# A change to a kernel

A Trainium2 kernel in Tile. Each change is traced through the code before it is run; then its result is given, and at the end why.

## The inputs

The reference program's inputs, by name, type and shape:

~~~text
x: float32 [16, 128, 1024]
ctx_4096: float32 [16, 128, 1024]
L0_xattn_Wq: float32 [1024, 1024]
L0_xattn_bq: float32 [1024]
L0_xattn_Wk: float32 [1024, 256]
L0_xattn_bk: float32 [256]
L0_xattn_Wv: float32 [1024, 256]
L0_xattn_bv: float32 [256]
L0_xattn_Wo: float32 [1024, 1024]
L0_xattn_bo: float32 [1024]
L0_ffn_kernel: bool [1024, 1024]
L0_ffn_scale: float32 []
~~~

## The kernel

This version passes the check below.

~~~python
import math
from contextlib import ExitStack
import concourse.bass as bass
import concourse.tile as tile
from concourse import mybir
from concourse.masks import make_identity
from concourse._compat import with_exitstack
FP = mybir.dt.float32
FR = mybir.dt.float32r
U8 = mybir.dt.uint8
AF = mybir.ActivationFunctionType
ALU = mybir.AluOpType
AX = mybir.AxisListType
PSUM = bass.MemoryType.PSUM
P = 128
EPS = 1e-5
FRACTION_EXC = 0.8
class Stream:
    def __init__(self):
        self.queue, self.events, self.now, self.n = [], [], 0.0, 0
    def add(self, *gens):
        self.queue.extend(gens)
    def later(self, us, fn):
        self.n += 1
        self.events.append((self.now + us, self.n, fn))
    def due(self):
        while self.events and min(self.events)[0] <= self.now:
            event = min(self.events)
            self.events.remove(event)
            self.now += event[2]() or 0.0
    def drain(self):
        while self.queue:
            self.due()
            try:
                self.now += next(self.queue[0])
            except StopIteration:
                self.queue.pop(0)
        while self.events:
            event = min(self.events)
            self.events.remove(event)
            self.now += event[2]() or 0.0
def mixed(dense, light):
    for us in dense:
        yield us
        yield next(light, 0.0)
    yield from light
@with_exitstack
def kernel_body(
    ctx: ExitStack,
    tc: tile.TileContext,
    x: bass.AP,
    key_value: bass.AP,
    Wq: bass.AP,
    bq: bass.AP,
    Wk: bass.AP,
    bk: bass.AP,
    Wv: bass.AP,
    bv: bass.AP,
    Wo: bass.AP,
    bo: bass.AP,
    ffn_w: bass.AP,
    ffn_scale: bass.AP,
    out: bass.AP,
):
    nc = tc.nc
    B, S, D = x.shape
    KV = Wk.shape[1]
    F = ffn_w.shape[1]
    HD = 32
    NG = D // KV
    NI = P // HD
    NA = KV // P
    NC = D // P
    GB = 2
    T = GB * S
    HALF = 512
    assert S == P and F == D and NG == NI and NC == NA * NG
    n_exc = round(D * FRACTION_EXC)
    w_inh = -FRACTION_EXC / (1.0 - FRACTION_EXC)
    scale = 1.0 / math.sqrt(HD)
    const = ctx.enter_context(tc.tile_pool(name="const", bufs=1))
    work = ctx.enter_context(tc.tile_pool(name="work", bufs=1))
    small = ctx.enter_context(tc.tile_pool(name="small", bufs=4))
    ps_mm = ctx.enter_context(tc.tile_pool(name="ps_mm", bufs=2, space=PSUM))
    ps_tp = ctx.enter_context(tc.tile_pool(name="ps_tp", bufs=2, space=PSUM))
    ps_sc = ctx.enter_context(tc.tile_pool(name="ps_sc", bufs=4, space=PSUM))
    ident = const.tile([P, P], FP, name="ident")
    make_identity(nc, ident)
    minus_half = const.tile([P, 1], FP, name="minus_half")
    nc.gpsimd.memset(minus_half, -0.5)
    wk_sb = const.tile([P, NC, KV], FP, name="wk_sb")
    wv_sb = const.tile([P, NC, KV], FP, name="wv_sb")
    wq_sb = const.tile([P, NA, NC, HALF], FP, name="wq_sb")
    wo_sb = const.tile([P, NA, NG, D], FP, name="wo_sb")
    wf_sb = const.tile([P, NC, F], FR, name="wf_sb")
    bqT = const.tile([P, NA, NG], FP, name="bqT")
    bkT = const.tile([P, NA], FP, name="bkT")
    bv_b = const.tile([P, KV], FP, name="bv_b")
    bo_b = const.tile([P, D], FP, name="bo_b")
    fscale = const.tile([P, 1], FP, name="fscale")
    xs, xns, cs = {}, {}, {}
    def load_ctx(b):
        c_t = work.tile([P, D], FP, tag="ctx", name=f"ctx{b}", bufs=2)
        nc.sync.dma_start(out=c_t, in_=key_value[b])
        cs[b] = c_t
    def load_x(b):
        x_t = work.tile([P, D], FP, tag="xn", name=f"xn{b}", bufs=2)
        nc.sync.dma_start(out=x_t, in_=x[b])
        xns[b] = x_t
    def load_residual(b):
        x_t = work.tile([P, D], FP, tag="x", name=f"x{b}", bufs=3)
        nc.sync.dma_start(out=x_t, in_=x[b])
        xs[b] = x_t
        for k in range(4):
            cut = slice(k * D // 4, (k + 1) * D // 4)
            stream.later(
                6.0 + 4.0 * k,
                lambda cut=cut: nc.gpsimd.tensor_add(x_t[:, cut], x_t[:, cut], bo_b[:, cut]) and None,
            )
    load_ctx(0)
    nc.sync.dma_start(out=wk_sb, in_=Wk.rearrange("(c p) n -> p c n", p=P))
    load_ctx(1)
    nc.sync.dma_start(out=wv_sb, in_=Wv.rearrange("(c p) n -> p c n", p=P))
    load_x(0)
    load_x(1)
    nc.gpsimd.dma_start(out=bkT, in_=bk)
    nc.gpsimd.dma_start(out=bv_b, in_=bv.partition_broadcast(P))
    nc.gpsimd.dma_start(out=bqT, in_=bq.rearrange("p (a g) -> p a g", a=NA))
    nc.gpsimd.dma_start(out=bo_b, in_=bo.partition_broadcast(P))
    nc.gpsimd.dma_start(out=fscale, in_=ffn_scale.partition_broadcast(P))
    bqs = const.tile([P, NA, NG], FP, name="bqs")
    for a in range(NA):
        nc.sync.dma_start(
            out=wq_sb[:, a],
            in_=Wq.rearrange("(c p) n -> p c n", p=P)[:, :, a * HALF : (a + 1) * HALF],
        )
    for a in range(NA):
        nc.sync.dma_start(
            out=wo_sb[:, a], in_=Wo.rearrange("(a g p) n -> p a g n", g=NG, p=P)[:, a]
        )
    raws = []
    def load_ffn():
        fw = ffn_w.rearrange("(c p) n -> p c n", p=P)
        for h in range(2):
            raw = work.tile([P, NC // 2, F], U8, tag="x", name=f"raw{h}", bufs=3)
            nc.sync.dma_start(out=raw, in_=fw[:, h * NC // 2 : (h + 1) * NC // 2])
            raws.append(raw)
    def convert_ffn():
        row_w = const.tile([P, 1], FP, name="row_w")
        nc.gpsimd.memset(row_w, 1.0)
        nc.gpsimd.affine_select(
            out=row_w,
            in_=row_w,
            compare_op=ALU.is_ge,
            fill=w_inh,
            base=n_exc % P - 1,
            pattern=[[0, 1]],
            channel_multiplier=-1,
        )
        for c in range(NC):
            raw = raws[c // (NC // 2)][:, c % (NC // 2)]
            if (c + 1) * P <= n_exc:
                nc.gpsimd.tensor_copy(wf_sb[:, c], raw)
            elif c * P >= n_exc:
                nc.vector.tensor_scalar_mul(wf_sb[:, c], raw, w_inh)
            else:
                nc.vector.tensor_scalar_mul(wf_sb[:, c], raw, row_w)
    def half_stats(stats, src, k):
        nc.vector.bn_stats(stats[:, k], src[:, k * HALF : (k + 1) * HALF])
    def normalize(dst, src, stats, name):
        mv = small.tile([P, 2], FP, tag="mv", name=f"mv_{name}")
        nc.vector.bn_aggr(mv, stats)
        ve = small.tile([P, 1], FP, tag="ve", name=f"ve_{name}")
        nc.vector.tensor_scalar_add(ve, mv[:, 1:2], EPS)
        rstd = small.tile([P, 1], FP, tag="rstd", name=f"rs_{name}")
        nc.gpsimd.tensor_tensor(rstd, ve, minus_half, ALU.pow)
        nc.vector.tensor_scalar(dst, src, mv[:, 0:1], rstd, ALU.subtract, ALU.mult)
    def new_stats(name):
        return small.tile([P, D // HALF, 6], FP, tag="stats", name=f"st_{name}")
    def accumulate(mm, pairs):
        n = len(pairs)
        for k, (lhsT, rhs) in enumerate(pairs):
            nc.tensor.matmul(mm, lhsT=lhsT, rhs=rhs, start=k == 0, stop=k == n - 1)
            if k % 2 == 1 and k < n - 1:
                yield 2 * rhs.shape[-1] / 600
    cTs, xTs, kTs, vs, qTs = {}, {}, {}, {}, {}
    HC = NC // 2
    def turned(store, srcs, grp, h, name):
        tT = work.tile([P, HC, T], FP, tag="tT", name=f"{name}T{grp}_{h}", bufs=3)
        store[grp, h] = tT
        for j in range(GB):
            b = grp * GB + j
            src = srcs.pop(b) if h == 1 else srcs[b]
            tp = ps_tp.tile([P, HC, P], FP, tag="tp", name=f"tp_{name}{b}_{h}")
            for c in range(HC):
                at = (h * HC + c) * P
                nc.tensor.transpose(tp[:, c], src[:, at : at + P], ident)
            dst = tT[:, :, j * S : (j + 1) * S]
            if j == 0:
                nc.scalar.copy(dst, tp)
            else:
                nc.vector.tensor_copy(dst, tp)
            yield 0.45
    def prep_ctx(grp):
        for h in range(2):
            yield from turned(cTs, cs, grp, h, "c")
    def prep_x(grp, h):
        yield from turned(xTs, xns, grp, h, "x")
    def chunk(store, grp, c):
        return store[grp, c // HC][:, c % HC]
    def norm_x(b):
        stats = new_stats(f"a{b}")
        for k in range(D // HALF):
            half_stats(stats, xns[b], k)
        normalize(xns[b], xns[b], stats, f"a{b}")
    def prep_k(grp):
        kT = work.tile([P, NA, T], FP, tag="kT", name=f"kT{grp}", bufs=2)
        kTs[grp] = kT
        for a in range(NA):
            mm = ps_mm.tile([P, T], FP, tag="mm", name=f"k_{grp}_{a}")
            yield from accumulate(
                mm, [(wk_sb[:, c, a * P : (a + 1) * P], chunk(cTs, grp, c)) for c in range(NC)]
            )
            nc.scalar.activation(kT[:, a], mm, AF.Identity, bias=bkT[:, a : a + 1])
            yield 0.85
    def prep_v(grp):
        for j in range(GB):
            b = grp * GB + j
            v = work.tile([P, KV], FP, tag="v", name=f"v{b}", bufs=4)
            mm = ps_mm.tile([P, KV], FP, tag="mm", name=f"v_{b}")
            yield from accumulate(
                mm, [(chunk(cTs, grp, c)[:, j * S : (j + 1) * S], wv_sb[:, c]) for c in range(NC)]
            )
            nc.vector.tensor_add(v, mm, bv_b)
            vs[b] = v
            yield 0.85
    def prep_q(grp, a):
        qT = work.tile([P, NG, T], FP, tag="qT", name=f"qT{grp}_{a}", bufs=2)
        qTs[grp, a] = qT
        for g in range(NG):
            mm = ps_mm.tile([P, T], FP, tag="mm", name=f"q_{grp}_{a}_{g}")
            yield from accumulate(
                mm, [(wq_sb[:, a, c, g * P : (g + 1) * P], chunk(xTs, grp, c)) for c in range(NC)]
            )
            if g % 2 == 0:
                nc.scalar.activation(
                    qT[:, g], mm, AF.Identity, bias=bqs[:, a, g : g + 1], scale=scale
                )
            else:
                nc.vector.tensor_scalar(
                    qT[:, g], mm, scale, bqs[:, a, g : g + 1], ALU.mult, ALU.add
                )
            yield 0.85
    yTs = {}
    def scores(b, a):
        grp, cols = b // GB, slice(b % GB * S, (b % GB + 1) * S)
        qT, kT = qTs[grp, a], kTs[grp]
        tiles = [ps_sc.tile([P, NG, S], FP, tag="sc", name=f"sc_{b}_{a}_{i}") for i in range(NI)]
        for g in range(NG):
            for i in range(NI):
                rows = slice(i * HD, (i + 1) * HD)
                nc.tensor.matmul(
                    tiles[i][:, g],
                    lhsT=qT[rows, g, cols],
                    rhs=kT[rows, a, cols],
                    start=True,
                    stop=True,
                )
        return tiles
    def exponentials(b, a, i, tile_):
        n = f"{b}_{a}_{i}"
        negm = small.tile([P, NG], FP, tag="negm", name=f"negm_{n}")
        nc.vector.tensor_reduce(negm, tile_, AX.X, ALU.max, negate=True)
        p = work.tile([P, NG, S], FP, tag="p", name=f"p_{n}", bufs=4)
        total = small.tile([P, NG], FP, tag="total", name=f"total_{n}")
        for g in range(NG):
            nc.scalar.activation(
                p[:, g],
                tile_[:, g],
                AF.Exp,
                bias=negm[:, g : g + 1],
                accum_out=total[:, g : g + 1],
            )
        return p, total
    def divide(b, a, i, p, total):
        inv = small.tile([P, NG], FP, tag="inv", name=f"inv_{b}_{a}_{i}")
        nc.vector.reciprocal(inv, total)
        nc.vector.tensor_mul(p, p, inv.unsqueeze(2).to_broadcast([P, NG, S]))
    def turn(b, a, i, p):
        tp = ps_tp.tile([P, NG, S], FP, tag="tp", name=f"tpp_{b}_{a}_{i}")
        for g in range(NG):
            nc.tensor.transpose(tp[:, g], p[:, g], ident)
        pt = work.tile([P, NG, S], FP, tag="pt", name=f"pt_{b}_{a}_{i}", bufs=4)
        if i % 2 == 0:
            nc.scalar.copy(pt, tp)
        else:
            nc.vector.tensor_copy(pt, tp)
        return pt
    def weighted(b, a, pts):
        mm = ps_mm.tile([P, NG, S], FP, tag="mm", name=f"av_{b}_{a}")
        for i in range(NI):
            h = a * NI + i
            nc.tensor.matmul(
                mm[i * HD : (i + 1) * HD],
                lhsT=vs[b][:, h * HD : (h + 1) * HD],
                rhs=pts[i],
                start=True,
                stop=True,
            )
        if a == 0:
            yTs[b] = work.tile([P, NA, NG, S], FP, tag="yT", name=f"yT{b}", bufs=2)
        nc.vector.tensor_copy(yTs[b][:, a], mm)
    x2Ts, x2ns, x2stats = {}, {}, {}
    def out_proj(b, h):
        yT, x_t = yTs[b], xs[b]
        if h == 0:
            x2stats[b] = new_stats(f"f{b}")
        cut = slice(h * HALF, (h + 1) * HALF)
        mm = ps_mm.tile([P, HALF], FP, tag="mm", name=f"o_{b}_{h}")
        yield from accumulate(
            mm, [(yT[:, c // NG, c % NG], wo_sb[:, c // NG, c % NG, cut]) for c in range(NC)]
        )
        nc.vector.tensor_add(x_t[:, cut], mm, x_t[:, cut])
        stream.later(1.0, lambda: half_stats(x2stats[b], x_t, h) and None)
        if h == 1:
            x2n = work.tile([P, D], FP, tag="xn", name=f"x2n{b}", bufs=2)
            x2ns[b] = x2n
            stream.later(2.5, lambda: normalize(x2n, x_t, x2stats.pop(b), f"f{b}"))
        yield 1.7
    def ffn_transpose(b):
        hi = work.tile([P, NC, S], FR, tag="x2h", name=f"x2h{b}", bufs=1)
        lo = work.tile([P, NC, S], FR, tag="x2l", name=f"x2l{b}", bufs=1)
        src = x2ns.pop(b)
        x2Ts[b] = (lo, hi)
        for h in range(NC // 4):
            tp = ps_tp.tile([P, 4, P], FP, tag="tp", name=f"tp_f{b}_{h}")
            for j in range(4):
                c = 4 * h + j
                nc.tensor.transpose(tp[:, j], src[:, c * P : (c + 1) * P], ident)
            cut = slice(4 * h, 4 * h + 4)
            nc.scalar.copy(hi[:, cut], tp)
            nc.vector.tensor_tensor(lo[:, cut], tp, hi[:, cut], ALU.subtract)
            yield 0.45
    def ffn(b):
        parts, x_t = x2Ts.pop(b), xs.pop(b)
        for h in range(F // HALF):
            cut = slice(h * HALF, (h + 1) * HALF)
            mm = ps_mm.tile([P, HALF], FP, tag="mm", name=f"f_{b}_{h}")
            pairs = [(part[:, c], wf_sb[:, c, cut]) for c in range(NC) for part in parts]
            for us in accumulate(mm, pairs):
                yield us / 4
            nc.vector.scalar_tensor_tensor(
                x_t[:, cut], mm, fscale, x_t[:, cut], ALU.mult, ALU.add
            )
            yield 0.43
        nc.gpsimd.dma_start(out=out[b], in_=x_t)
    def attend(b, a, length):
        tiles = scores(b, a)
        stream.now += 1.2
        pts = [None] * NI
        for i in range(NI):
            def first(i=i):
                p, total = exponentials(b, a, i, tiles[i])
                stream.later(2.3, lambda: divide(b, a, i, p, total))
                def third():
                    pts[i] = turn(b, a, i, p)
                    return 0.45
                stream.later(length / 2 - 3.0, third)
            stream.later(0.7 + 2.4 * i, first)
        return pts
    nothing = iter(())
    with tc.manual_schedule():
        stream = Stream()
        stream.add(prep_ctx(0), prep_k(0))
        stream.drain()
        nc.vector.tensor_scalar_mul(bqs, bqT, scale)
        for j in range(GB):
            norm_x(j)
        stream.add(prep_v(0), prep_x(0, 0), prep_x(0, 1), prep_q(0, 0))
        stream.drain()
        NGRP = B // GB
        for grp in range(NGRP):
            b0, b1, nxt = grp * GB, grp * GB + 1, grp + 1
            p0, p1 = b0 - 2, b0 - 1
            first, more = grp == 0, nxt < NGRP
            for q in range(2 * NA):
                b, a = grp * GB + q % GB, q // GB
                pts = attend(b, a, 22.0 if more and not first else 15.0)
                if q == 0:
                    if first:
                        load_ffn()
                        stream.later(12.0, convert_ffn)
                        stream.add(prep_q(grp, 1))
                    else:
                        stream.add(out_proj(p0, 1), out_proj(p1, 0))
                        if more:
                            stream.add(mixed(out_proj(p1, 1), ffn_transpose(p0)))
                    if more:
                        load_ctx(nxt * GB)
                        load_ctx(nxt * GB + 1)
                    if first:
                        load_x(nxt * GB)
                        load_x(nxt * GB + 1)
                elif q == 1:
                    if first:
                        stream.add(prep_ctx(nxt), prep_k(nxt))
                        for j in range(GB):
                            stream.later(5.0 + 5.0 * j, lambda j=j: norm_x(nxt * GB + j))
                    elif more:
                        stream.add(prep_q(grp, 1), mixed(ffn(p0), prep_ctx(nxt)))
                    else:
                        stream.add(mixed(out_proj(p1, 1), ffn_transpose(p0)), prep_q(grp, 1))
                    load_residual(b0)
                elif q == 2:
                    if more:
                        if first:
                            stream.add(prep_v(nxt), prep_x(nxt, 0), prep_x(nxt, 1))
                        else:
                            load_x(nxt * GB)
                            load_x(nxt * GB + 1)
                            stream.later(9.0, lambda: norm_x(nxt * GB))
                            stream.later(15.0, lambda: norm_x(nxt * GB + 1))
                            stream.add(
                                mixed(prep_k(nxt), ffn_transpose(p1)), prep_v(nxt), ffn(p1)
                            )
                    else:
                        stream.add(ffn(p0), ffn_transpose(p1), ffn(p1))
                    if more:
                        load_residual(b1)
                elif more:
                    if not first:
                        stream.add(prep_x(nxt, 0))
                    light = nothing if first else prep_x(nxt, 1)
                    stream.add(mixed(out_proj(b0, 0), light), prep_q(nxt, 0))
                else:
                    load_residual(b1)
                    stream.add(out_proj(b0, 0), out_proj(b0, 1))
                stream.drain()
                weighted(b, a, pts)
                stream.now += 1.0
        stream.add(
            out_proj(b1, 0),
            mixed(out_proj(b1, 1), ffn_transpose(b0)),
            ffn(b0),
            ffn_transpose(b1),
            ffn(b1),
        )
        stream.drain()
_INS = [
    "x",
    "ctx_4096",
    "L0_xattn_Wq",
    "L0_xattn_bq",
    "L0_xattn_Wk",
    "L0_xattn_bk",
    "L0_xattn_Wv",
    "L0_xattn_bv",
    "L0_xattn_Wo",
    "L0_xattn_bo",
    "L0_ffn_kernel",
    "L0_ffn_scale",
]
_OUTS = [((16, 128, 1024), "float32")]
def kernel(**inputs):
    import numpy as _np
    import concourse.bacc as _bacc
    import concourse.tile as _tile
    from concourse import mybir as _mybir
    from concourse.bass_utils import run_bass_kernel_spmd as _run
    nc = _bacc.Bacc("TRN2", target_bir_lowering=False, num_devices=1)
    arrays, args = {}, []
    for name in _INS:
        a = _np.ascontiguousarray(inputs[name])
        if name == "L0_xattn_Wq":
            a = _np.ascontiguousarray(a.reshape(1024, 2, 4, 4, 32).transpose(0, 1, 3, 2, 4)).reshape(1024, 1024)
        elif name == "L0_xattn_bq":
            a = _np.ascontiguousarray(a.reshape(2, 4, 4, 32).transpose(1, 3, 0, 2)).reshape(128, 8)
        elif name == "L0_xattn_bk":
            a = _np.ascontiguousarray(a.reshape(2, 128).transpose(1, 0))
        elif name == "L0_xattn_Wo":
            a = _np.ascontiguousarray(a.reshape(2, 4, 4, 32, 1024).transpose(0, 2, 1, 3, 4)).reshape(1024, 1024)
        arrays[f"in_{name}_dram"] = a
        args.append(nc.dram_tensor(f"in_{name}_dram", a.shape, _mybir.dt.from_np(a.dtype), kind="ExternalInput").ap())
    for i, (shape, dtype) in enumerate(_OUTS):
        dt = _mybir.dt.from_np(_np.dtype(dtype))
        args.append(nc.dram_tensor(f"out_{i}_dram", shape, dt, kind="ExternalOutput").ap())
    with _tile.TileContext(nc) as tc:
        kernel_body(tc, *args)
    r = _run(nc, [arrays], core_ids=[0])
    got = tuple(r.results[0][f"out_{i}_dram"] for i in range(len(_OUTS)))
    return got[0]
~~~

## The check

Each version is built for the chip and then run in the instruction-level simulator with its race detector on. The run must end, and the outputs must be finite and agree with the reference within bounds. A version can fail by a data race, a semaphore race, a deadlock, NaN or inf, wrong values, a read of memory that it has not written, or a refusal by the build. The simulator fills memory that was never written with NaN and refuses most reads of bytes that still belong to an earlier tile. Tile gives a tile its slot at its first write; tiles of one tag take their slots in the order in which the code first writes them, while other ready work may be reordered; a deadlock over slots is found when the kernel is built.

## Change 1, to the kernel above

~~~diff
--- before.py
+++ after.py
@@ -23,27 +23,38 @@
     def later(self, us, fn):
         self.n += 1
         self.events.append((self.now + us, self.n, fn))
-    def due(self):
-        while self.events and min(self.events)[0] <= self.now:
-            event = min(self.events)
-            self.events.remove(event)
-            self.now += event[2]() or 0.0
-    def drain(self):
+    def fire(self):
+        event = min(self.events)
+        self.events.remove(event)
+        self.now += event[2]() or 0.0
+    def piece(self):
         while self.queue:
-            self.due()
             try:
                 self.now += next(self.queue[0])
+                return True
             except StopIteration:
                 self.queue.pop(0)
-        while self.events:
-            event = min(self.events)
-            self.events.remove(event)
-            self.now += event[2]() or 0.0
-def mixed(dense, light):
-    for us in dense:
+        return False
+    def run(self, until, keep=lambda: False):
+        while self.now < until or keep():
+            while self.events and min(self.events)[0] <= self.now:
+                self.fire()
+            if not self.piece():
+                if not self.events:
+                    return
+                self.fire()
+    def drain(self):
+        while self.queue or self.events:
+            self.run(self.now + 1.0)
+def mixed(dense, light, skip=0):
+    for n, us in enumerate(dense):
         yield us
-        yield next(light, 0.0)
+        if n >= skip:
+            yield next(light, 0.0)
     yield from light
+def once(fn, *args):
+    fn(*args)
+    yield 0.0
 @with_exitstack
 def kernel_body(
     ctx: ExitStack,
@@ -79,6 +90,7 @@
     w_inh = -FRACTION_EXC / (1.0 - FRACTION_EXC)
     scale = 1.0 / math.sqrt(HD)
     const = ctx.enter_context(tc.tile_pool(name="const", bufs=1))
+    dram = ctx.enter_context(tc.tile_pool(name="dram", bufs=1, space=bass.MemoryType.DRAM))
     work = ctx.enter_context(tc.tile_pool(name="work", bufs=1))
     small = ctx.enter_context(tc.tile_pool(name="small", bufs=4))
     ps_mm = ctx.enter_context(tc.tile_pool(name="ps_mm", bufs=2, space=PSUM))
@@ -90,8 +102,6 @@
     nc.gpsimd.memset(minus_half, -0.5)
     wk_sb = const.tile([P, NC, KV], FP, name="wk_sb")
     wv_sb = const.tile([P, NC, KV], FP, name="wv_sb")
-    wq_sb = const.tile([P, NA, NC, HALF], FP, name="wq_sb")
-    wo_sb = const.tile([P, NA, NG, D], FP, name="wo_sb")
     wf_sb = const.tile([P, NC, F], FR, name="wf_sb")
     bqT = const.tile([P, NA, NG], FP, name="bqT")
     bkT = const.tile([P, NA], FP, name="bkT")
@@ -104,11 +114,11 @@
         nc.sync.dma_start(out=c_t, in_=key_value[b])
         cs[b] = c_t
     def load_x(b):
-        x_t = work.tile([P, D], FP, tag="xn", name=f"xn{b}", bufs=2)
+        x_t = work.tile([P, D], FP, tag="xn", name=f"xn{b}", bufs=3)
         nc.sync.dma_start(out=x_t, in_=x[b])
         xns[b] = x_t
     def load_residual(b):
-        x_t = work.tile([P, D], FP, tag="x", name=f"x{b}", bufs=3)
+        x_t = work.tile([P, D], FP, tag="x", name=f"x{b}", bufs=2)
         nc.sync.dma_start(out=x_t, in_=x[b])
         xs[b] = x_t
         for k in range(4):
@@ -129,20 +139,40 @@
     nc.gpsimd.dma_start(out=bo_b, in_=bo.partition_broadcast(P))
     nc.gpsimd.dma_start(out=fscale, in_=ffn_scale.partition_broadcast(P))
     bqs = const.tile([P, NA, NG], FP, name="bqs")
-    for a in range(NA):
-        nc.sync.dma_start(
-            out=wq_sb[:, a],
-            in_=Wq.rearrange("(c p) n -> p c n", p=P)[:, :, a * HALF : (a + 1) * HALF],
-        )
-    for a in range(NA):
-        nc.sync.dma_start(
-            out=wo_sb[:, a], in_=Wo.rearrange("(a g p) n -> p a g n", g=NG, p=P)[:, a]
-        )
+    PIECE = 1024
+    RING = 8
+    feed, pieces = [], []
+    def want(src):
+        feed.append(src)
+        return len(feed) - 1
+    def fetch():
+        n = len(pieces)
+        if n < len(feed):
+            t = work.tile([P, PIECE], FP, tag="piece", name=f"piece{n}", bufs=RING)
+            src = feed[n]()
+            nc.sync.dma_start(out=t.rearrange("p (c n) -> p c n", c=src.shape[1]), in_=src)
+            pieces.append(t)
+    def q_block(r, o, k):
+        src = Wq.rearrange("(r c p) n -> r p c n", r=2, p=P)[r]
+        at = o * HALF + k * HALF // 2
+        return src[:, :, at : at + HALF // 2]
+    def o_block(r, o, k):
+        src = Wo.rearrange("(r k c p) n -> r k p c n", r=2, k=2, p=P)[r, k]
+        return src[:, :, o * HALF : (o + 1) * HALF]
+    sums = {
+        (w, n, k): dram.tile([P, PIECE], FP, name=f"{w}_{n}_{k}")
+        for w in "qo"
+        for n in range(1, 5)
+        for k in range(2)
+    }
+    def want_sum(w, n, k):
+        c = 4 if w == "q" else 2
+        return want(lambda: sums[w, n, k].rearrange("p (c n) -> p c n", c=c))
     raws = []
     def load_ffn():
         fw = ffn_w.rearrange("(c p) n -> p c n", p=P)
         for h in range(2):
-            raw = work.tile([P, NC // 2, F], U8, tag="x", name=f"raw{h}", bufs=3)
+            raw = work.tile([P, NC // 2, F], U8, tag="x", name=f"raw{h}", bufs=2)
             nc.sync.dma_start(out=raw, in_=fw[:, h * NC // 2 : (h + 1) * NC // 2])
             raws.append(raw)
     def convert_ffn():
@@ -234,34 +264,132 @@
             nc.vector.tensor_add(v, mm, bv_b)
             vs[b] = v
             yield 0.85
-    def prep_q(grp, a):
-        qT = work.tile([P, NG, T], FP, tag="qT", name=f"qT{grp}_{a}", bufs=2)
-        qTs[grp, a] = qT
+    S4 = [P, NG, S]
+    ADD, SUB, MULT = ALU.add, ALU.subtract, ALU.mult
+    def prep_q_plain(a, at):
+        for j in range(GB):
+            qTs[j, a] = work.tile(S4, FP, tag="qT", name=f"qT{j}_{a}", bufs=6)
         for g in range(NG):
-            mm = ps_mm.tile([P, T], FP, tag="mm", name=f"q_{grp}_{a}_{g}")
+            mm = ps_mm.tile([P, GB, S], FP, tag="mm", name=f"q_{a}_{g}")
+            k, cols = g // 2, slice(g % 2 * P, (g % 2 + 1) * P)
             yield from accumulate(
-                mm, [(wq_sb[:, a, c, g * P : (g + 1) * P], chunk(xTs, grp, c)) for c in range(NC)]
-            )
-            if g % 2 == 0:
-                nc.scalar.activation(
-                    qT[:, g], mm, AF.Identity, bias=bqs[:, a, g : g + 1], scale=scale
+                mm,
+                [
+                    (
+                        pieces[at[c // HC, k]].rearrange("p (c n) -> p c n", c=HC)[:, c % HC, cols],
+                        chunk(xTs, 0, c),
+                    )
+                    for c in range(NC)
+                ],
+            )
+            nc.scalar.activation(
+                qTs[0, a][:, g], mm[:, 0], AF.Identity, bias=bqs[:, a, g : g + 1], scale=scale
+            )
+            nc.vector.tensor_scalar(
+                qTs[1, a][:, g], mm[:, 1], scale, bqs[:, a, g : g + 1], MULT, ADD
+            )
+            yield 0.85
+    def product(mm, pairs, start):
+        for n, (part, some) in enumerate(pairs):
+            for k, (lhsT, rhs) in enumerate(some):
+                nc.tensor.matmul(
+                    mm if part is None else mm[:, part],
+                    lhsT=lhsT,
+                    rhs=rhs,
+                    start=start and n == k == 0,
+                    stop=k == len(some) - 1,
+                    skip_group_check=True,
                 )
-            else:
-                nc.vector.tensor_scalar(
-                    qT[:, g], mm, scale, bqs[:, a, g : g + 1], ALU.mult, ALU.add
-                )
-            yield 0.85
+                if k % 2 == 1:
+                    yield 2 * rhs.shape[-1] / 600
+    def seven(name, product_of, read):
+        u = ps_mm.tile([P, HALF], FP, tag="mm", name=f"{name}_u")
+        yield from product_of("a11 b11", u, True)
+        read(u, "c11")
+        mm = ps_mm.tile([P, HALF], FP, tag="mm", name=f"{name}_c")
+        yield from product_of("a12 b21", mm, True)
+        read(mm, "c11")
+        yield from product_of("s2 t2", u, False)
+        read(u, "c12")
+        mm = ps_mm.tile([P, HALF], FP, tag="mm", name=f"{name}_v")
+        yield from product_of("s1 t1", mm, True)
+        read(mm, "c22")
+        yield from product_of("s3 t3", u, False)
+        read(u, "c22")
+        yield from product_of("s4 b22", mm, False)
+        read(mm, "c12")
+        yield from product_of("a22 t4", u, False)
+        read(u, "c21")
+    PRODUCTS = ["a11 b11", "a12 b21", "s2 t2", "s1 t1", "s3 t3", "s4 b22", "a22 t4"]
+    def prep_q(grp):
+        blocks = {"a11": (0, 0), "a12": (1, 0), "a22": (1, 1)}
+        ids = {}
+        for prod in PRODUCTS:
+            left = prod.split()[0]
+            for k in range(2):
+                if left in blocks:
+                    r, o = blocks[left]
+                    ids[prod, k] = want(lambda r=r, o=o, k=k: q_block(r, o, k))
+                else:
+                    ids[prod, k] = want_sum("q", int(left[1]), k)
+        def run():
+            half = {}
+            for h in range(2):
+                for j in range(GB):
+                    half[f"b{h + 1}{j + 1}"] = xTs[grp, h][:, :, j * S : (j + 1) * S]
+            t = {n: work.tile(S4, FP, tag="comb", name=f"t{n}_{grp}", bufs=4) for n in range(1, 5)}
+            for n, left, right in ((1, "b12", "b11"), (2, "b22", 1), (3, "b22", "b12"), (4, "b21", 2)):
+                right = t[right] if right in t else half[right]
+                nc.vector.tensor_tensor(t[n], half[left], right, SUB)
+                half[f"t{n}"] = t[n]
+            b0 = grp * GB
+            out = {
+                f"c{o + 1}{j + 1}": work.tile(S4, FP, tag="qT", name=f"qT{b0 + j}_{o}", bufs=6)
+                for o in range(NA)
+                for j in range(GB)
+            }
+            for o in range(NA):
+                for j in range(GB):
+                    qTs[b0 + j, o] = out[f"c{o + 1}{j + 1}"]
+            written = set()
+            def product_of(prod, mm, start):
+                rhs = half[prod.split()[1]]
+                mm = mm.rearrange("p (g n) -> p g n", g=NG)
+                for k in range(2):
+                    w = pieces[ids[prod, k]].rearrange("p (c n) -> p c n", c=HC)
+                    yield from product(
+                        mm,
+                        [
+                            (
+                                2 * k + g,
+                                [(w[:, c, g * P : (g + 1) * P], rhs[:, c]) for c in range(HC)],
+                            )
+                            for g in range(2)
+                        ],
+                        start and k == 0,
+                    )
+                    fetch()
+            def read(mm, c):
+                mm = mm.rearrange("p (g n) -> p g n", g=NG)
+                if c in written:
+                    other = out[c]
+                else:
+                    other = bqs[:, int(c[1]) - 1].unsqueeze(2).to_broadcast(S4)
+                written.add(c)
+                nc.vector.scalar_tensor_tensor(out[c], mm, scale, other, MULT, ADD)
+            yield from seven(f"q{grp}", product_of, read)
+        return run()
     yTs = {}
     def scores(b, a):
         grp, cols = b // GB, slice(b % GB * S, (b % GB + 1) * S)
-        qT, kT = qTs[grp, a], kTs[grp]
+        qT, kT = qTs[b, a], kTs[grp]
         tiles = [ps_sc.tile([P, NG, S], FP, tag="sc", name=f"sc_{b}_{a}_{i}") for i in range(NI)]
         for g in range(NG):
             for i in range(NI):
                 rows = slice(i * HD, (i + 1) * HD)
                 nc.tensor.matmul(
                     tiles[i][:, g],
-                    lhsT=qT[rows, g, cols],
+                    lhsT=qT[rows, g],
                     rhs=kT[rows, a, cols],
                     start=True,
                     stop=True,
@@ -297,7 +425,7 @@
             nc.vector.tensor_copy(pt, tp)
         return pt
     def weighted(b, a, pts):
-        mm = ps_mm.tile([P, NG, S], FP, tag="mm", name=f"av_{b}_{a}")
+        mm = ps_tp.tile([P, NG, S], FP, tag="tp", name=f"av_{b}_{a}")
         for i in range(NI):
             h = a * NI + i
             nc.tensor.matmul(
@@ -307,29 +435,68 @@
                 start=True,
                 stop=True,
             )
-        if a == 0:
-            yTs[b] = work.tile([P, NA, NG, S], FP, tag="yT", name=f"yT{b}", bufs=2)
-        nc.vector.tensor_copy(yTs[b][:, a], mm)
+        yTs[b, a] = work.tile(S4, FP, tag="yT", name=f"yT{b}_{a}", bufs=7)
+        nc.vector.tensor_copy(yTs[b, a], mm)
     x2Ts, x2ns, x2stats = {}, {}, {}
-    def out_proj(b, h):
-        yT, x_t = yTs[b], xs[b]
-        if h == 0:
-            x2stats[b] = new_stats(f"f{b}")
-        cut = slice(h * HALF, (h + 1) * HALF)
-        mm = ps_mm.tile([P, HALF], FP, tag="mm", name=f"o_{b}_{h}")
-        yield from accumulate(
-            mm, [(yT[:, c // NG, c % NG], wo_sb[:, c // NG, c % NG, cut]) for c in range(NC)]
-        )
-        nc.vector.tensor_add(x_t[:, cut], mm, x_t[:, cut])
-        stream.later(1.0, lambda: half_stats(x2stats[b], x_t, h) and None)
-        if h == 1:
-            x2n = work.tile([P, D], FP, tag="xn", name=f"x2n{b}", bufs=2)
-            x2ns[b] = x2n
-            stream.later(2.5, lambda: normalize(x2n, x_t, x2stats.pop(b), f"f{b}"))
-        yield 1.7
+    def out_proj(grp):
+        blocks = {"b11": (0, 0), "b21": (1, 0), "b22": (1, 1)}
+        ids = {}
+        for prod in PRODUCTS:
+            right = prod.split()[1]
+            for k in range(2):
+                if right in blocks:
+                    r, o = blocks[right]
+                    ids[prod, k] = want(lambda r=r, o=o, k=k: o_block(r, o, k))
+                else:
+                    ids[prod, k] = want_sum("o", int(right[1]), k)
+        def run():
+            b0 = grp * GB
+            half = {f"a{j + 1}{a + 1}": yTs.pop((b0 + j, a)) for j in range(GB) for a in range(NA)}
+            s = {n: work.tile(S4, FP, tag="comb", name=f"s{n}_{grp}", bufs=4) for n in range(1, 5)}
+            for n, left, right, op in (
+                (1, "a22", "a21", ADD),
+                (2, 1, "a11", SUB),
+                (3, "a11", "a21", SUB),
+                (4, "a12", 2, SUB),
+            ):
+                left = s[left] if left in s else half[left]
+                right = s[right] if right in s else half[right]
+                nc.vector.tensor_tensor(s[n], left, right, op)
+                half[f"s{n}"] = s[n]
+            stats = [new_stats(f"f{b0 + j}") for j in range(GB)]
+            reads = dict.fromkeys(["c11", "c12", "c21", "c22"], 0)
+            def product_of(prod, mm, start):
+                lhsT = half[prod.split()[0]]
+                for k in range(2):
+                    w = pieces[ids[prod, k]].rearrange("p (c n) -> p c n", c=2)
+                    for c in range(2):
+                        nc.tensor.matmul(
+                            mm,
+                            lhsT=lhsT[:, 2 * k + c],
+                            rhs=w[:, c],
+                            start=start and k == c == 0,
+                            stop=k == c == 1,
+                            skip_group_check=True,
+                        )
+                    fetch()
+                    yield 2 * HALF / 600
+            def read(mm, c):
+                j, h = int(c[1]) - 1, int(c[2]) - 1
+                x_t, cols = xs[b0 + j], slice(h * HALF, (h + 1) * HALF)
+                nc.vector.tensor_add(x_t[:, cols], mm, x_t[:, cols])
+                reads[c] += 1
+                if reads[c] < (1 if c == "c21" else 2):
+                    return
+                stream.later(1.0, lambda: half_stats(stats[j], x_t, h) and None)
+                if c in ("c12", "c21"):
+                    x2n = work.tile([P, D], FP, tag="xn", name=f"x2n{b0 + j}", bufs=3)
+                    x2ns[b0 + j] = x2n
+                    stream.later(2.5, lambda: normalize(x2n, x_t, stats[j], f"f{b0 + j}"))
+            yield from seven(f"o{grp}", product_of, read)
+        return run()
     def ffn_transpose(b):
-        hi = work.tile([P, NC, S], FR, tag="x2h", name=f"x2h{b}", bufs=1)
-        lo = work.tile([P, NC, S], FR, tag="x2l", name=f"x2l{b}", bufs=1)
+        hi = work.tile([P, NC, S], FR, tag="x2h", name=f"x2h{b}", bufs=2)
+        lo = work.tile([P, NC, S], FR, tag="x2l", name=f"x2l{b}", bufs=2)
         src = x2ns.pop(b)
         x2Ts[b] = (lo, hi)
         for h in range(NC // 4):
@@ -368,82 +535,150 @@
                 stream.later(length / 2 - 3.0, third)
             stream.later(0.7 + 2.4 * i, first)
         return pts
-    nothing = iter(())
+    def combine(w, k, part):
+        if w == "q":
+            a11, a12, a21, a22 = [part[r, o] for o in range(2) for r in range(2)]
+            ops = [(a22, a21, a22, ADD), (a21, a11, a21, SUB), (a11, a22, a11, SUB), (a12, a12, a11, SUB)]
+            order = (a22, a11, a21, a12)
+        else:
+            b11, b12, b21, b22 = [part[r, o] for r in range(2) for o in range(2)]
+            ops = [(b11, b12, b11, SUB), (b12, b22, b12, SUB), (b22, b22, b11, SUB), (b21, b21, b22, SUB)]
+            order = (b11, b22, b12, b21)
+        for dst, left, right, op in ops:
+            for h in range(2):
+                cols = slice(h * HALF, (h + 1) * HALF)
+                nc.vector.tensor_tensor(dst[:, cols], left[:, cols], right[:, cols], op)
+            yield
+        for n, t in enumerate(order):
+            nc.gpsimd.dma_start(out=sums[w, n + 1, k], in_=t)
+    def spread(gen, us, then=lambda: None):
+        def step():
+            if next(gen, "end") != "end":
+                stream.later(us, step)
+            else:
+                then()
+        stream.later(us, step)
+    def load_o_part(k):
+        part = {}
+        for r in range(2):
+            for o in range(2):
+                tag = ("x2h", "x2l")[o]
+                t = work.tile([P, PIECE], FP, tag=tag, name=f"wo{k}_{r}_{o}", bufs=2)
+                nc.sync.dma_start(out=t.rearrange("p (c n) -> p c n", c=2), in_=o_block(r, o, k))
+                part[r, o] = t
+        return part
+    BLOCKS = [(r, o) for r in range(2) for o in range(2)]
+    NGRP = B // GB
     with tc.manual_schedule():
         stream = Stream()
+        at_q = {}
+        for k in range(2):
+            for o in range(2):
+                for r in range(2):
+                    at_q[r, o, k] = want(lambda r=r, o=o, k=k: q_block(r, o, k))
+        qs, os = {1: prep_q(1)}, {}
+        for grp in range(NGRP):
+            os[grp] = out_proj(grp)
+            if grp + 2 < NGRP:
+                qs[grp + 2] = prep_q(grp + 2)
+        for _ in range(RING):
+            fetch()
+        o_part = load_o_part(0)
+        def plain(a):
+            return prep_q_plain(a, {(r, k): at_q[r, a, k] for r in range(2) for k in range(2)})
         stream.add(prep_ctx(0), prep_k(0))
         stream.drain()
         nc.vector.tensor_scalar_mul(bqs, bqT, scale)
         for j in range(GB):
             norm_x(j)
-        stream.add(prep_v(0), prep_x(0, 0), prep_x(0, 1), prep_q(0, 0))
+        stream.add(prep_v(0), prep_x(0, 0), prep_x(0, 1), plain(0))
         stream.drain()
-        NGRP = B // GB
+        for j in range(GB):
+            load_ctx(GB + j)
+        def get_x(b, us):
+            load_x(b)
+            stream.later(us, lambda: norm_x(b))
+        def get_ctx(grp):
+            if grp < NGRP:
+                for j in range(GB):
+                    load_ctx(grp * GB + j)
+        def residuals(grp):
+            for j in range(GB):
+                load_residual(grp * GB + j)
+        def sums_of_wq():
+            def of_half(k):
+                def then():
+                    for _ in range(4):
+                        fetch()
+                    if k == 0:
+                        of_half(1)
+                    else:
+                        spread(combine("o", 1, load_o_part(1)), 1.5)
+                spread(combine("q", k, {(r, o): pieces[at_q[r, o, k]] for r, o in BLOCKS}), 1.3, then)
+            of_half(0)
         for grp in range(NGRP):
             b0, b1, nxt = grp * GB, grp * GB + 1, grp + 1
             p0, p1 = b0 - 2, b0 - 1
             first, more = grp == 0, nxt < NGRP
+            length = 17.9 if first else 24.5 if more else 14.0
+            if first:
+                load_ffn()
+                spread(combine("o", 0, o_part), 1.5)
+                stream.later(12.0, convert_ffn)
+                stream.add(
+                    once(get_x, nxt * GB, 22.0),
+                    once(get_x, nxt * GB + 1, 27.0),
+                    plain(1),
+                    once(sums_of_wq),
+                    prep_ctx(nxt),
+                    once(get_ctx, nxt + 1),
+                    prep_k(nxt),
+                    prep_v(nxt),
+                    once(residuals, grp),
+                    prep_x(nxt, 0),
+                    prep_x(nxt, 1),
+                    qs[nxt],
+                )
+            elif more:
+                stream.add(
+                    mixed(os[grp - 1], prep_ctx(nxt), 6),
+                    once(get_ctx, nxt + 1),
+                    once(get_x, nxt * GB, 6.0),
+                    mixed(prep_k(nxt), ffn_transpose(p0), 4),
+                    once(get_x, nxt * GB + 1, 6.0),
+                    mixed(prep_v(nxt), ffn_transpose(p1), 2),
+                    ffn(p0),
+                    mixed(ffn(p1), prep_x(nxt, 0), 12),
+                    once(residuals, grp),
+                    prep_x(nxt, 1),
+                    qs[nxt],
+                )
+            else:
+                stream.add(
+                    os[grp - 1],
+                    ffn_transpose(p0),
+                    ffn(p0),
+                    ffn_transpose(p1),
+                    ffn(p1),
+                    once(residuals, grp),
+                )
             for q in range(2 * NA):
                 b, a = grp * GB + q % GB, q // GB
-                pts = attend(b, a, 22.0 if more and not first else 15.0)
-                if q == 0:
-                    if first:
-                        load_ffn()
-                        stream.later(12.0, convert_ffn)
-                        stream.add(prep_q(grp, 1))
-                    else:
-                        stream.add(out_proj(p0, 1), out_proj(p1, 0))
-                        if more:
-                            stream.add(mixed(out_proj(p1, 1), ffn_transpose(p0)))
-                    if more:
-                        load_ctx(nxt * GB)
-                        load_ctx(nxt * GB + 1)
-                    if first:
-                        load_x(nxt * GB)
-                        load_x(nxt * GB + 1)
-                elif q == 1:
-                    if first:
-                        stream.add(prep_ctx(nxt), prep_k(nxt))
-                        for j in range(GB):
-                            stream.later(5.0 + 5.0 * j, lambda j=j: norm_x(nxt * GB + j))
-                    elif more:
-                        stream.add(prep_q(grp, 1), mixed(ffn(p0), prep_ctx(nxt)))
-                    else:
-                        stream.add(mixed(out_proj(p1, 1), ffn_transpose(p0)), prep_q(grp, 1))
-                    load_residual(b0)
-                elif q == 2:
-                    if more:
-                        if first:
-                            stream.add(prep_v(nxt), prep_x(nxt, 0), prep_x(nxt, 1))
-                        else:
-                            load_x(nxt * GB)
-                            load_x(nxt * GB + 1)
-                            stream.later(9.0, lambda: norm_x(nxt * GB))
-                            stream.later(15.0, lambda: norm_x(nxt * GB + 1))
-                            stream.add(
-                                mixed(prep_k(nxt), ffn_transpose(p1)), prep_v(nxt), ffn(p1)
-                            )
-                    else:
-                        stream.add(ffn(p0), ffn_transpose(p1), ffn(p1))
-                    if more:
-                        load_residual(b1)
-                elif more:
-                    if not first:
-                        stream.add(prep_x(nxt, 0))
-                    light = nothing if first else prep_x(nxt, 1)
-                    stream.add(mixed(out_proj(b0, 0), light), prep_q(nxt, 0))
+                start = stream.now
+                pts = attend(b, a, length)
+                if q == 2 * NA - 1:
+                    stream.run(start + length - 2.0, lambda: stream.queue)
                 else:
-                    load_residual(b1)
-                    stream.add(out_proj(b0, 0), out_proj(b0, 1))
-                stream.drain()
+                    stream.run(start + length - 2.0)
+                stream.run(stream.now, lambda: None in pts)
                 weighted(b, a, pts)
                 stream.now += 1.0
         stream.add(
-            out_proj(b1, 0),
-            mixed(out_proj(b1, 1), ffn_transpose(b0)),
-            ffn(b0),
-            ffn_transpose(b1),
-            ffn(b1),
+            os[NGRP - 1],
+            ffn_transpose(B - 2),
+            ffn(B - 2),
+            ffn_transpose(B - 1),
+            ffn(B - 1),
         )
         stream.drain()
 _INS = [
~~~

### Trace

1. Hunks in order.
- `Stream` becomes `fire`/`piece`/`run`/`drain`; `mixed` gains `skip`; `once` is new.
- A DRAM pool is added. `wq_sb` and `wo_sb` go. `xn` has 3 bufs, `x` 2.
- Weights stream through tag `piece` (8 slots). `sums` holds 16 DRAM tiles.
- `prep_q_plain`, `product`, `seven`, `prep_q` write `qT` (6 bufs) and use `comb` (4).
- `scores` indexes `qTs[b, a]`; `weighted` moves to `ps_tp`; `yT` has 7 bufs of one half each.
- `out_proj` becomes a seven-product form; `x2h`/`x2l` have 2 bufs.
- `combine`, `spread`, `load_o_part` and the schedule are new.

2. Space. KV = 256, so wk and wv take 8 KiB each and wf 32; const is about 54976 B. Work in KiB: ctx 8, xn 12, x 8, piece 32, tT 12, kT 4, v 4, qT 12, comb 8, p 8, pt 8, yT 14, x2h+x2l 16, which is 146 KiB = 149504 B. Small is about 1024 B. The total of 205504 B lies 7488 B under 208 KiB. PSUM is 2+2+4 = 8 banks. It fits.

3. Is the algebra right? `combine("q")` gives a22=a21+a22 (S1), a21=a11-a21 (S3), a11=S1-a11 (S2), a12=a12-S2 (S4), stored in the order S1, S2, S3, S4. The "o" branch gives T1=b12-b11, T3=b22-b12, T2=b22-T1, b21-T2. The on-chip `t` and `s` lists match. `seven`: c11=P1+P2; u=P1+S2T2 goes to c12; S1T1 goes to c22; u+S3T3 goes to c22; S1T1+S4b22 goes to c12; u+a22(b21-T2) goes to c21. These are the four Winograd blocks. The bias enters on the first read of each c only, through `written`. It is correct.

4. Layout. `q_block` is [128,4,256] at column o*512+k*256; `product` targets part 2k+g with columns g*P. `o_block` is [128,2,512], paired with `lhsT[:, 2 * k + c]`. Both agree with the old (a, g) order.

5. PSUM bits. Only part 0's first matmul carries `start`. The Trainium skill's PSUM page says that clears the bits of the whole bank, and a matmul without it overwrites where clear and adds where set. Parts 1 to 3 therefore overwrite, then add. Later products into `u` and `_v` add to set bits; Vector reads leave the bits alone. Each of these tiles covers one bank, so no other group clears them.

6. Slots of `mm`. `u` stays live while `_c` and then `_v` use the other slot. `_v` needs `_c` released; its last read is the second `read(mm, "c11")`, earlier in the code, and slots come from a free pool. Could another user enter midway? The lights mixed with `os` and the interleaved `weighted` and `turn` all use `ps_tp`. Closed.

7. Piece numbering. `at_q` = k*4+o*2+r, pieces 0..7. qs[1] is 8..21, os[0] 22..35, qs[2] 36..49, then os[1]. Execution takes the same order. The constants hold: 8 fetched, 8 more from `then`, one fetch per half product afterwards, so piece n+8 follows the last use of n.

8. Are DRAM sums written before they are fetched? Half k=0's fetch takes 8..11, all raw blocks. Half k=1's `then` fetches 12..15 = sums 2,0; 2,1; 1,0; 1,1. The generator issues its four DMAs in the same `next` that ends it, so `then` comes after them. The danger is qs[1] fetching first. Ten steps of 1.3 run against pieces 4×0.45 (ctx), 8×0.85 (k), 8×0.85 (v), 4×0.45 (x). Steps fall after ctx3, k1, k3, k5, k7, v1, v3, v5, v7, and x1 or x2. qs[1] begins after x4. Jumps in `now` only bring steps forward. Closed, with two or three pieces to spare.

9. The `o` sums. Piece 26 (o,2,0) is the 11th fetch inside qs[1], about 17 us in; `combine("o", 1)` takes five 1.5 us steps from x1 or x2. It comes first. `load_o_part(1)` reuses x2h/x2l slots that half 0 released around 7.5 us into the group.

10. In-place combination. The combination overwrites pieces 0..7; `once(sums_of_wq)` stands after `plain(1)`, their last matmul reader. Pieces 8..11 take the slots of 0..3 once the sum DMAs finish, which Tile orders.

11. qT. Four are live at group start (two in group 0, before `plain(1)`), six slots. The first writes are c11, c12, c22, c21; the last two need scores q=0 and q=1 traced. In group 0, qs starts about 31 us in, during q=1; later groups start it past 60 us. Enough.

12. xn. In group 1: x2n0, xn4 (loaded right after `os`), x2n1, then xn5. xn5 needs x2n0 free; `ffn_transpose(p0)` was exhausted in the preceding `mixed`. In group 0, `norm_x` at 22 and 27 us precedes `prep_x(nxt, 0)`, which has 29.1 us of pieces before it.

13. yT, tT, x, comb. yT peaks at 4+3. `prep_x(nxt, 1)` takes a cT slot after `prep_v`. x0 and x1 replace the raws after `convert_ffn` at 12 us. `t` and `s` alternate without overlap.

14. Normalisation order. c12's event is due 2.5 us later, while the seventh product takes 2×1.7 us, so x2n of j=0 exists before `ffn_transpose(p0)` even in the last group. c22 finishes before c21, so j=1 has both halves. 

15. Residual bias adds at 6 to 18 us must precede the stats. In middle groups 24.8 us of work follows `residuals`. In the last group the queue is 39.4 us; each q consumes at least 10.55, so the queue empties in q=3 at no later than start+10.75, below `until` = start+12. The empty queue then makes `run` fire every remaining event. Closed.

16. Operands. In `prep_q_plain` the output is `[P, GB, S]` while rhs is `[P, 256]`; sizes agree at 256 in one bank, and the values land in order. Whether the builder demands equal ranks is not printed. The `sums` tiles are 16 separate DRAM tiles. No GpSimd compute operand is in PSUM.

17. Forecast: no fault follows from the lines. The riskiest access is the fetch of `sums["q", 2, 1]`, closed by `then()` running only after the combination's DMAs and before qs[1]. What remains is builder acceptance of the differing matmul ranks.

Verdict before the run: it passes the check (chance of passing: 80 in 100).

### Result

The version passed the check. It also gave the right result on a Trainium2 chip.

## Why change 1 passed

A near version read memory that it had not written, or went out of bounds:

~~~text
RuntimeError: Attempt to read data for sbuf tensor st_f0_1170 (id: 200) accessed memory that's potentially conflicting with
  - st_a0_196 (line 209, id: 36)
~~~

From that version to this one:

~~~diff
--- before.py
+++ after.py
@@ -486,6 +486,7 @@
                 nc.vector.tensor_add(x_t[:, cols], mm, x_t[:, cols])
                 reads[c] += 1
-                if reads[c] == (1 if c == "c21" else 2):
-                    stream.later(1.0, lambda: half_stats(stats[j], x_t, h) and None)
+                if reads[c] < (1 if c == "c21" else 2):
+                    return
+                stream.later(1.0, lambda: half_stats(stats[j], x_t, h) and None)
                 if c in ("c12", "c21"):
                     x2n = work.tile([P, D], FP, tag="xn", name=f"x2n{b0 + j}", bufs=3)
~~~

`out_proj` reads `c12` twice: after `s2 t2` (third product) and after `s4 b22` (sixth). Only the second read completes that half of `x_t`. The easiest place to break was the tail of `read`, where statistics and normalisation are queued.

`if reads[c] < (1 if c == "c21" else 2): return` ends the first call for `c12` before either is queued. On the second call `half_stats` is due 1.0 later and `normalize` 2.5 later. The other half, `c11`, was completed by the second product, so `bn_aggr` finds both records of `stats[0]` written.

In the near version the count guarded only `half_stats`. The first `c12` read still entered `if c in ("c12", "c21")` and queued `normalize` 2.5 us ahead. The second `c12` read lies three products (about 10.2 us) further on, so `stats[:, 1]` of `st_f0` had no writer yet. The message fits: a read of `st_f0` met bytes still held by `st_a0`. The reading instruction is not named; it is likely the `bn_aggr` in `normalize`.

The deciding rule comes from the check: most reads of bytes never written, or still an earlier tile's, are refused. Tile orders a read after writes already traced; it cannot supply one traced later. The near version on a chip: not run.

The trace in hindsight. The forecast was right. Step 14 comes closest to the deciding place: it orders `c12`'s normalisation before `ffn_transpose(p0)` and `c22` before `c21`, but never tests the first `c12` read or quotes the early `return`.

Step 9 is false in "Piece 26 (o,2,0) is the 11th fetch inside qs[1], about 17 us in" as the deadline for `combine("o", 1)`. Eleven half products of about 1.71 us give about 18.8 us, and piece 26 is a k=0 sum, written by `combine("o", 0)`. The first sum of half 1 is piece 27, the twelfth fetch, at about 20.5 us. The conclusion stands with more room.

Step 11 is false in "during q=1". The 31 us are queued work only. Each q also moves `now` by 1.2 for the scores, 4×0.45 for the turns and 1.0 at its end, so q=0 and q=1 consume about 13 us of the queue each and `qs[1]` starts in q=2. Both scores are traced by then, so the slots suffice.

Step 13 is false in "yT peaks at 4+3". `os` holds about 24 us of work, and even in the last group three q's consume at least 31.65 us, so it ends before the third `weighted`. The peak is at most 4+2, within the seven slots.

Step 16 left open whether a `[P, GB, S]` output with a rank-2 rhs is accepted; the result settles that it is.

To carry over. When a block is accumulated over several partial reads, check that every follow-up action, normalisation as well as statistics, sits behind the count of the last read, and trace the first read by hand.
